# First raw-semaphore version of the conditional channel mix, split-precision feed-forward matmul and per-batch LoRA, with dynamic loops on five engines

A Trainium2 kernel in raw Bass, reviewed for correctness before it was run.

## The reference

~~~python
import numpy as np
import jax
import jax.numpy as jnp
def _softmax(x, axis=-1):
    return jax.nn.softmax(x, axis=axis)
def _gelu(x):
    return jax.nn.gelu(x, approximate=True)
def _silu(x):
    return jax.nn.silu(x)
def _sigmoid(x):
    return jax.nn.sigmoid(x)
def _layernorm(x, axis=-1, eps=1e-05):
    m = jnp.mean(x, axis=axis, keepdims=True)
    v = jnp.var(x, axis=axis, keepdims=True)
    return (x - m) / jnp.sqrt(v + eps)
def _scatter_add(tgt, idx, src, axis=0):
    return tgt.at[idx].add(src)
def _segment_sum(src, seg, n):
    return jax.ops.segment_sum(src, seg, n)
kernel_name = 'mk_adaln_ffn_d1_seqx_r4_7d5846'
def setup_inputs(seed: int=0):
    np.random.seed(seed)
    _w = jnp.asarray
    def _rec_inputs():
        import jax
        import jax.numpy as jnp
        _rk = jax.random.key(seed)
        x = -0.000125 + 0.9999 * jax.random.normal(jax.random.fold_in(_rk, 1), (64, 64, 1024), jnp.float32)
        _lenS = 64 - jax.random.randint(jax.random.fold_in(_rk, 7), (64,), 0, max(1, 64 // 4) + 1, jnp.int32)
        _lenS2 = 64 - jax.random.randint(jax.random.fold_in(_rk, 8), (64,), 0, max(1, 64 // 4) + 1, jnp.int32)
        cond_128 = 0.0061147 + 1.02565 * jax.random.normal(jax.random.fold_in(_rk, 11), (64, 128), jnp.float32)
        return (x, cond_128)
    x, cond_128 = _rec_inputs()
    def _L0_cond_setup():
        import jax, jax.numpy as jnp
        import numpy as np
        K = 8
        T = 1.0
        D_EMBD = 128
        IN_C = 64
        OUT_C = 64
        BS = 32
        H = 1024
        HID = 128
        key = jax.random.key(seed)
        ks = jax.random.split(key, 10)
        s = lambda fan_in: 1.0 / np.sqrt(fan_in)
        return {'x': jax.random.normal(ks[0], (BS, IN_C, H), dtype=jnp.float32), 'embedding': jax.random.normal(ks[1], (BS, D_EMBD), dtype=jnp.float32), 'W0': jax.random.normal(ks[2], (D_EMBD, HID), dtype=jnp.float32) * s(D_EMBD), 'b0': jnp.zeros((HID,), dtype=jnp.float32), 'W1': jax.random.normal(ks[3], (HID, HID), dtype=jnp.float32) * s(HID), 'b1': jnp.zeros((HID,), dtype=jnp.float32), 'W2': jax.random.normal(ks[4], (HID, K), dtype=jnp.float32) * s(HID), 'b2': jnp.zeros((K,), dtype=jnp.float32), 'weight': jax.random.normal(ks[5], (K, OUT_C, IN_C, 1), dtype=jnp.float32) * s(IN_C), 'bias_k': jax.random.normal(ks[6], (K, OUT_C), dtype=jnp.float32) * 0.1}
    _L0_cond_all = _L0_cond_setup()
    _L0_cond_in = {k: v for k, v in _L0_cond_all.items() if k in ('W0', 'b0', 'W1', 'b1', 'W2', 'b2', 'weight', 'bias_k')}
    del _L0_cond_all
    def _L0_ffn_setup():
        import jax, jax.numpy as jnp
        import numpy as np
        LORA_RANK = 16
        LORA_ALPHA = 16
        LORA_SCALE = LORA_ALPHA / LORA_RANK
        key = jax.random.key(seed)
        k1, k2, k3, k4, k5 = jax.random.split(key, 5)
        B, S, D_IN, D_OUT, N_LORA, R = (8, 512, 1024, 1024, 3, LORA_RANK)
        std = 1.0 / np.sqrt(D_IN)
        x = jax.random.normal(k1, (B, S, D_IN), dtype=jnp.float32)
        weight = jax.random.truncated_normal(k2, -3.0, 3.0, (D_OUT, D_IN), dtype=jnp.float32) * std
        bias = jax.random.normal(k3, (D_OUT,), dtype=jnp.float32) * 0.01
        lora_A = jax.random.normal(k4, (N_LORA, R, D_IN), dtype=jnp.float32) * std
        lora_B = jax.random.normal(k5, (N_LORA, D_OUT, R), dtype=jnp.float32) * 0.02
        lora_start_indices = jnp.arange(4, dtype=jnp.int64) * 2
        return {'x': x, 'weight': weight, 'bias': bias, 'lora_A': lora_A, 'lora_B': lora_B, 'lora_start_indices': lora_start_indices}
    _L0_ffn_all = _L0_ffn_setup()
    _L0_ffn_in = {k: v for k, v in _L0_ffn_all.items() if k in ('weight', 'bias', 'lora_A', 'lora_B', 'lora_start_indices')}
    del _L0_ffn_all
    return {'x': x, 'cond_128': cond_128, 'L0_cond_W0': _L0_cond_in['W0'], 'L0_cond_b0': _L0_cond_in['b0'], 'L0_cond_W1': _L0_cond_in['W1'], 'L0_cond_b1': _L0_cond_in['b1'], 'L0_cond_W2': _L0_cond_in['W2'], 'L0_cond_b2': _L0_cond_in['b2'], 'L0_cond_weight': _L0_cond_in['weight'], 'L0_cond_bias_k': _L0_cond_in['bias_k'], 'L0_ffn_weight': _L0_ffn_in['weight'], 'L0_ffn_bias': _L0_ffn_in['bias'], 'L0_ffn_lora_A': _L0_ffn_in['lora_A'], 'L0_ffn_lora_B': _L0_ffn_in['lora_B'], 'L0_ffn_lora_start_indices': _L0_ffn_in['lora_start_indices']}
def reference(x, cond_128, L0_cond_W0, L0_cond_b0, L0_cond_W1, L0_cond_b1, L0_cond_W2, L0_cond_b2, L0_cond_weight, L0_cond_bias_k, L0_ffn_weight, L0_ffn_bias, L0_ffn_lora_A, L0_ffn_lora_B, L0_ffn_lora_start_indices):
    import jax
    import jax.numpy as jnp
    def _L0_cond_ref(x, embedding, W0, b0, W1, b1, W2, b2, weight, bias_k):
        import jax, jax.numpy as jnp
        import numpy as np
        K = 8
        T = 1.0
        D_EMBD = 128
        IN_C = 64
        OUT_C = 64
        BS = 32
        H = 1024
        HID = 128
        h = jax.nn.gelu(embedding @ W0 + b0, approximate=False)
        h = jax.nn.gelu(h @ W1 + b1, approximate=False)
        att = jax.nn.softmax((h @ W2 + b2) / T, axis=-1)
        agg_w = jnp.einsum('bk,koi->boi', att, weight[..., 0])
        agg_b = att @ bias_k
        out = jnp.einsum('boi,bih->boh', agg_w, x) + agg_b[:, :, None]
        return out
    def _L0_ffn_ref(x, weight, bias, lora_A, lora_B, lora_start_indices):
        import jax, jax.numpy as jnp
        import numpy as np
        LORA_RANK = 16
        LORA_ALPHA = 16
        LORA_SCALE = LORA_ALPHA / LORA_RANK
        y = jnp.einsum('bsd,od->bso', x, weight) + bias
        B = x.shape[0]
        seg = jnp.searchsorted(lora_start_indices, jnp.arange(B), side='right') - 1
        adapter_idx = jnp.clip(seg - 1, 0, lora_A.shape[0] - 1)
        A = lora_A[adapter_idx]
        Bw = lora_B[adapter_idx]
        lo = jnp.einsum('bsr,bor->bso', jnp.einsum('bsd,brd->bsr', x, A), Bw) * LORA_SCALE
        use_lora = (seg > 0)[:, None, None]
        return y + jnp.where(use_lora, lo, jnp.zeros((), dtype=y.dtype))
    x = x + _L0_ffn_ref(_L0_cond_ref(x, cond_128, L0_cond_W0, L0_cond_b0, L0_cond_W1, L0_cond_b1, L0_cond_W2, L0_cond_b2, L0_cond_weight, L0_cond_bias_k), L0_ffn_weight, L0_ffn_bias, L0_ffn_lora_A, L0_ffn_lora_B, L0_ffn_lora_start_indices)
    return x
_drawn_inputs = setup_inputs
def setup_inputs(seed=0):
    import zlib
    import numpy as np
    out = dict(_drawn_inputs(seed))
    spreads = {'L0_cond_b0': (0.0, 0.593), 'L0_cond_b1': (0.0, 0.343), 'L0_cond_b2': (0.0, 0.315)}
    factors = {'L0_ffn_bias': 6.031}
    for name, (base, spread) in spreads.items():
        noise = np.random.default_rng([zlib.crc32(name.encode()), seed]).standard_normal(out[name].shape)
        drawn = base * np.exp(spread * noise) if base else spread * noise
        out[name] = jnp.asarray(drawn.astype(out[name].dtype))
    for name, factor in factors.items():
        out[name] = (out[name] * factor).astype(out[name].dtype)
    return out
~~~

## The kernel

A first version; none has passed the check yet.

The kernel computes x + FFN(cond(x)) over 32 tiles of two batches each. A small MLP with softmax builds a block-diagonal mixing matrix per tile. The mixed tile is produced already transposed, then split into float32r high and low parts for a three-product matmul against a split weight. The LoRA down-projection runs once per two tiles, with a mask that selects the adapter, and the bias rides as a row of ones in the LoRA up-projection. Loads, mixing, splitting, main matmuls and stores are pipelined with four x slots, two output buffers and monotone semaphores, and the middle 24 tiles run in a `Fori` loop.

~~~python
from contextlib import ExitStack
import concourse.bass as bass
from concourse import mybir
BATCH = 64
CHAN = 64
HID = 1024
EMB = 128
NMIX = 8
NLORA = 3
RANK = 16
P = 128
NPAIR = P // CHAN
TILES = BATCH // NPAIR
KC = HID // P
HALF = 512
NH = HID // HALF
LR = NLORA * RANK
LOW = 64
SLOTS = 4
GROUP = 2
GROWS = GROUP * P
BANK_KC = HALF // P
NBANK = KC // BANK_KC
REP = P // NMIX
OG = CHAN // REP
T_CHUNK = 1
def adaln_ffn(nc, x, cond_t, w0, b0, w1, b1, w2, b2, mixw, bias_k, w_t, ffn_bias, lora_a_t, lora_b_t, starts, out):
    F32 = mybir.dt.float32
    F32R = mybir.dt.float32r
    I32 = mybir.dt.int32
    ALU = mybir.AluOpType
    ACT = mybir.ActivationFunctionType
    AX_X = mybir.AxisListType.X
    agg_b_dram = nc.dram_tensor("agg_b_scratch", [BATCH, CHAN], F32, kind="Internal").ap()
    ctx = ExitStack()
    with ctx:
        def sb(name, shape, dt=F32):
            return ctx.enter_context(nc.sbuf_tensor(name, shape, dt))
        def ps(name, shape):
            return ctx.enter_context(nc.psum_tensor(name, shape, F32))
        def sem(name):
            return ctx.enter_context(nc.semaphore(name))
        w_hi = sb("w_hi", [P, KC, HID], F32R)
        w_lo = sb("w_lo", [P, KC, HID], F32R)
        w_stage = sb("w_stage", [P, SLOTS, HID])
        x_tile = sb("x_tile", [P, SLOTS, HID])
        u_hi = sb("u_hi", [P, SLOTS // GROUP, KC, GROWS], F32R)
        u_lo = sb("u_lo", [P, SLOTS // GROUP, KC, GROWS], F32R)
        u_sum = sb("u_sum", [P, NBANK, BANK_KC, P])
        out_tile = sb("out_tile", [P, 2, HID])
        mix_blk = sb("mix_blk", [P, TILES, P])
        agg_b_all = sb("agg_b_all", [P, BATCH * CHAN])
        a_stage = sb("a_stage", [P, KC, LR])
        a_parts = sb("a_parts", [P, KC, P], F32R)
        b_stage = sb("b_stage", [P, HID])
        b_hi = sb("b_hi", [P, HID], F32R)
        b_lo = sb("b_lo", [P, HID], F32R)
        t_low_a = sb("t_low_a", [LR, GROWS])
        t_sum = sb("t_sum", [LR, GROWS])
        t_masked = sb("t_masked", [LR, GROWS])
        t_parts = sb("t_parts", [P, 2, GROWS], F32R)
        cond_sb = sb("cond_sb", [EMB, BATCH])
        w0_sb = sb("w0_sb", [EMB, P])
        w1_sb = sb("w1_sb", [P, P])
        w2_sb = sb("w2_sb", [P, NMIX])
        b0_sb = sb("b0_sb", [P, 1])
        b1_sb = sb("b1_sb", [P, 1])
        b2_sb = sb("b2_sb", [BATCH, NMIX])
        h1 = sb("h1", [P, BATCH])
        h2 = sb("h2", [P, BATCH])
        logits = sb("logits", [BATCH, NMIX])
        top = sb("top", [BATCH, 1])
        neg_top = sb("neg_top", [BATCH, 1])
        expd = sb("expd", [BATCH, NMIX])
        exp_sum = sb("exp_sum", [BATCH, 1])
        exp_inv = sb("exp_inv", [BATCH, 1])
        att_rep = sb("att_rep", [BATCH, REP, NMIX])
        att_t = sb("att_t", [P, BATCH])
        att_diag = sb("att_diag", [P, REP, BATCH])
        diag = sb("diag", [P, REP])
        ident = sb("ident", [BATCH, BATCH])
        mixw_sb = sb("mixw_sb", [P, OG, 2, CHAN])
        bias_k_sb = sb("bias_k_sb", [NMIX, CHAN])
        agg_b_sb = sb("agg_b_sb", [BATCH, CHAN])
        starts_i = sb("starts_i", [LR, 2], I32)
        starts_f = sb("starts_f", [LR, 2])
        batch_i = sb("batch_i", [LR, BATCH], I32)
        batch_f = sb("batch_f", [LR, BATCH])
        want = sb("want", [LR, 2])
        mask_a = sb("mask_a", [LR, BATCH])
        mask_b = sb("mask_b", [LR, BATCH])
        mask = sb("mask", [LR, BATCH])
        out_ps = [[ps(f"out_ps{i}{h}", [P, HALF]) for h in range(NH)] for i in range(2)]
        mix_ps = [ps(f"mix_ps{h}", [P, BANK_KC, P]) for h in range(NBANK)]
        t_ps = ps("t_ps", [P, GROWS])
        cond_ps = ps("cond_ps", [P, HALF])
        setup_ps = [out_ps[0][0], out_ps[0][1], out_ps[1][0], out_ps[1][1]]
        x_in = [sem(f"x_in{s}") for s in range(SLOTS)]
        w_in = [sem(f"w_in{s}") for s in range(SLOTS)]
        cond_in = sem("cond_in")
        w1_in = sem("w1_in")
        w2_in = sem("w2_in")
        mixw_in = sem("mixw_in")
        bias_k_in = sem("bias_k_in")
        starts_in = sem("starts_in")
        a_in = sem("a_in")
        b_in = sem("b_in")
        consts_made = sem("consts_made")
        consts_used = sem("consts_used")
        b_cleared = sem("b_cleared")
        h1_summed = sem("h1_summed")
        h1_ready = sem("h1_ready")
        h2_summed = sem("h2_summed")
        h2_ready = sem("h2_ready")
        logits_summed = sem("logits_summed")
        logits_ready = sem("logits_ready")
        top_ready = sem("top_ready")
        exp_ready = sem("exp_ready")
        soft = sem("soft")
        att_ready = sem("att_ready")
        att_t_summed = sem("att_t_summed")
        att_t_ready = sem("att_t_ready")
        diag_ready = sem("diag_ready")
        agg_b_summed = sem("agg_b_summed")
        agg_b_ready = sem("agg_b_ready")
        agg_b_out = sem("agg_b_out")
        agg_b_in = sem("agg_b_in")
        mixw_summed = sem("mixw_summed")
        mixw_used = sem("mixw_used")
        blk_cleared = sem("blk_cleared")
        blk_even = sem("blk_even")
        blk_odd = sem("blk_odd")
        starts_ready = sem("starts_ready")
        mask_parts = sem("mask_parts")
        mask_ready = sem("mask_ready")
        parts_cleared = sem("parts_cleared")
        w_hi_ready = sem("w_hi_ready")
        w_lo_ready = sem("w_lo_ready")
        a_hi_ready = sem("a_hi_ready")
        a_lo_ready = sem("a_lo_ready")
        b_hi_ready = sem("b_hi_ready")
        b_lo_ready = sem("b_lo_ready")
        mix_done = sem("mix_done")
        u_summed = sem("u_summed")
        u_hi_ready = sem("u_hi_ready")
        u_lo_ready = sem("u_lo_ready")
        t_done = sem("t_done")
        t_low_copied = sem("t_low_copied")
        t_summed = sem("t_summed")
        t_masked_ready = sem("t_masked_ready")
        t_hi_ready = sem("t_hi_ready")
        t_lo_ready = sem("t_lo_ready")
        tile_done = sem("tile_done")
        tile_added = sem("tile_added")
        stored = [sem(f"stored{i}") for i in range(2)]
        block = ctx.enter_context(nc.Block())
        def all_steps(engine, step):
            for s in range(SLOTS):
                step(s, s)
            with engine.Fori(1, TILES // SLOTS - 1) as turn:
                for s in range(SLOTS):
                    step(turn * SLOTS + s, s)
            for s in range(SLOTS):
                step(TILES - SLOTS + s, s)
        def is_first(j, count):
            return isinstance(j, int) and j < count
        def has_next(j):
            return not isinstance(j, int) or j + GROUP < TILES
        def uses_before(j, s, ring):
            return (j - s % ring) // ring if isinstance(j, int) else (j - s % ring) // ring
        @block.sync
        def _(sp):
            sp.dma_start(cond_sb[:], cond_t).then_inc(cond_in, 16)
            sp.dma_start(w0_sb[:], w0).then_inc(cond_in, 16)
            for s in range(GROUP):
                sp.dma_start(x_tile[:, s, :], x[s]).then_inc(x_in[s], 16)
            for c in range(KC):
                if c >= SLOTS:
                    sp.wait_ge(w_hi_ready, c - SLOTS + 1)
                    sp.wait_ge(w_lo_ready, c - SLOTS + 1)
                sp.dma_start(w_stage[:, c % SLOTS, :], w_t[c]).then_inc(w_in[c % SLOTS], 16)
            for s in range(GROUP, SLOTS):
                sp.dma_start(x_tile[:, s, :], x[s]).then_inc(x_in[s], 16)
            def step(j, s):
                sp.wait_ge(tile_added, j + 1)
                sp.dma_start(out[j], out_tile[:, s % 2, :]).then_inc(stored[s % 2], 16)
                if not isinstance(j, int) or j + SLOTS < TILES:
                    sp.dma_start(x_tile[:, s, :], x[j + SLOTS]).then_inc(x_in[s], 16)
            all_steps(sp, step)
            for i in range(2):
                sp.wait_ge(stored[i], 16 * TILES // 2)
        @block.gpsimd
        def _(pool):
            pool.memset(diag[:], 1.0).then_inc(consts_used, 1)
            pool.wait_ge(consts_used, 1)
            pool.affine_select(out=diag[:], in_=diag[:], compare_op=ALU.is_ge, fill=0.0, base=0,
                               pattern=[[-NMIX, REP]], channel_multiplier=1).then_inc(consts_used, 1)
            pool.wait_ge(consts_used, 2)
            pool.affine_select(out=diag[:], in_=diag[:], compare_op=ALU.is_ge, fill=0.0, base=NMIX - 1,
                               pattern=[[NMIX, REP]], channel_multiplier=-1).then_inc(consts_made, 1)
            pool.memset(ident[:], 0.0).then_inc(consts_used, 1)
            pool.wait_ge(consts_used, 3)
            pool.affine_select(out=ident[:], in_=ident[:], compare_op=ALU.not_equal, fill=1.0, base=0,
                               pattern=[[-1, BATCH]], channel_multiplier=1).then_inc(consts_made, 1)
            pool.dma_start(bias_k_sb[:], bias_k).then_inc(bias_k_in, 16)
            pool.memset(mix_blk[:], 0.0).then_inc(blk_cleared, 1)
            pool.wait_ge(blk_cleared, 1)
            pool.memset(a_parts[:].bitcast(F32), 0.0).then_inc(parts_cleared, 1)
            pool.wait_ge(parts_cleared, 1)
            pool.memset(t_parts[32:LOW, :, :].bitcast(F32), 1.0).then_inc(parts_cleared, 1)
            pool.wait_ge(parts_cleared, 2)
            pool.memset(t_parts[P - 32:P, :, :].bitcast(F32), 0.0).then_inc(parts_cleared, 1)
            pool.wait_ge(parts_cleared, 3)
            pool.iota(batch_i[:], [[1, BATCH]], 0, 0).then_inc(consts_made, 1)
            pool.memset(want[:], 1.0).then_inc(consts_used, 1)
            pool.wait_ge(consts_used, 4)
            pool.affine_select(out=want[:, 0:1], in_=want[:, 0:1], compare_op=ALU.is_ge, fill=0.0,
                               base=RANK - 1, pattern=[[0, 1]], channel_multiplier=-1).then_inc(consts_made, 1)
            pool.affine_select(out=want[:, 1:2], in_=want[:, 1:2], compare_op=ALU.is_ge, fill=0.0,
                               base=-RANK, pattern=[[0, 1]], channel_multiplier=1).then_inc(consts_used, 1)
            pool.wait_ge(consts_used, 5)
            pool.affine_select(out=want[:, 1:2], in_=want[:, 1:2], compare_op=ALU.is_ge, fill=0.0,
                               base=2 * RANK - 1, pattern=[[0, 1]], channel_multiplier=-1).then_inc(consts_made, 1)
        @block.scalar
        def _(act):
            act.dma_start(b0_sb[:], b0).then_inc(cond_in, 16)
            act.dma_start(w1_sb[:], w1).then_inc(w1_in, 16)
            act.dma_start(b1_sb[:], b1).then_inc(w1_in, 16)
            act.dma_start(w2_sb[:], w2).then_inc(w2_in, 16)
            act.dma_start(b2_sb[:], b2.to_broadcast([BATCH, NMIX])).then_inc(w2_in, 16)
            for half in range(2):
                act.dma_start(mixw_sb[:, :, half, :], mixw).then_inc(mixw_in, 16)
            act.dma_start(starts_i[:, 0:1], starts[2:3, :].to_broadcast([LR, 1])).then_inc(starts_in, 16)
            act.dma_start(starts_i[0:RANK, 1:2], starts[1:2, :].to_broadcast([RANK, 1])).then_inc(starts_in, 16)
            act.dma_start(starts_i[RANK:LR, 1:2], starts[3:4, :].to_broadcast([LR - RANK, 1])).then_inc(starts_in, 16)
            act.dma_start(a_stage[:], lora_a_t).then_inc(a_in, 16)
            act.wait_ge(b_cleared, 1)
            act.dma_start(b_stage[0:LR, :], lora_b_t).then_inc(b_in, 16)
            act.dma_start(b_stage[LR:LR + 1, :], ffn_bias).then_inc(b_in, 16)
            act.dma_start(b_stage[LOW:LOW + LR, :], lora_b_t).then_inc(b_in, 16)
            act.wait_ge(h1_summed, 1)
            act.activation(h1[:], cond_ps[:, 0:BATCH], ACT.Gelu, bias=b0_sb[:, 0:1]).then_inc(h1_ready, 1)
            act.wait_ge(h2_summed, 1)
            act.activation(h2[:], cond_ps[:, BATCH:2 * BATCH], ACT.Gelu, bias=b1_sb[:, 0:1]).then_inc(h2_ready, 1)
            act.wait_ge(top_ready, 1)
            act.activation(expd[:], logits[:], ACT.Exp, bias=neg_top[:, 0:1],
                           accum_out=exp_sum[:, 0:1]).then_inc(exp_ready, 1)
            act.wait_ge(agg_b_summed, 1)
            act.activation(agg_b_sb[:], cond_ps[0:BATCH, 256:256 + CHAN], ACT.Copy).then_inc(agg_b_ready, 1)
            act.wait_ge(agg_b_ready, 1)
            act.dma_start(agg_b_dram, agg_b_sb[:]).then_inc(agg_b_out, 16)
            act.wait_ge(agg_b_out, 16)
            act.dma_start(agg_b_all[:], agg_b_dram.rearrange("(a b) c -> a (b c)", a=1)
                          .to_broadcast([P, BATCH * CHAN])).then_inc(agg_b_in, 16)
            def w_high(c):
                act.wait_ge(w_in[c % SLOTS], 16 * (c // SLOTS + 1))
                act.activation(w_hi[:, c, :], w_stage[:, c % SLOTS, :], ACT.Copy).then_inc(w_hi_ready, 1)
            def blk_odd_part(n):
                act.wait_ge(mixw_summed, n + 1)
                q, h = n // 2, n % 2
                lo = CHAN + q * REP + h * REP // 2
                act.activation(mix_blk[CHAN:P, :, lo:lo + REP // 2].rearrange("p t o -> p o t"),
                               setup_ps[n % 4][CHAN:P, :].rearrange("p (o t b) -> p o t b", b=2, t=TILES)[:, :, :, 1],
                               ACT.Copy).then_inc(blk_odd, 1)
            act.wait_ge(blk_cleared, 1)
            for n in range(2 * OG):
                w_high(n)
                blk_odd_part(n)
            def u_high(j, s):
                for h in range(NBANK):
                    act.wait_ge(u_summed, NBANK * j + h + 1)
                    act.activation(u_hi[:, s // GROUP, h * BANK_KC:(h + 1) * BANK_KC, (s % GROUP) * P:(s % GROUP + 1) * P],
                                   u_sum[:, h, :, :], ACT.Copy).then_inc(u_hi_ready, 1)
            for j in range(GROUP):
                u_high(j, j)
            act.wait_ge(parts_cleared, 3)
            act.wait_ge(a_in, 16)
            act.activation(a_parts[:, :, 0:LR], a_stage[:], ACT.Copy).then_inc(a_hi_ready, 1)
            act.wait_ge(b_in, 48)
            act.activation(b_hi[:], b_stage[:], ACT.Copy).then_inc(b_hi_ready, 1)
            def step(j, s):
                if s % GROUP == 0:
                    g = j // GROUP if isinstance(j, int) else j // GROUP
                    act.wait_ge(t_done, g + 1)
                    act.activation(t_low_a[:], t_ps[LOW:LOW + LR, :], ACT.Copy).then_inc(t_low_copied, 1)
                    act.wait_ge(t_masked_ready, g + 1)
                    act.activation(t_parts[0:LR, s // GROUP, :], t_masked[:], ACT.Copy).then_inc(t_hi_ready, 1)
                if has_next(j):
                    u_high(j + GROUP, (s + GROUP) % SLOTS)
            all_steps(act, step)
        @block.vector
        def _(dve):
            dve.memset(b_stage[:], 0.0).then_inc(b_cleared, 1)
            def w_low(c):
                dve.wait_ge(w_hi_ready, c + 1)
                dve.tensor_tensor(w_lo[:, c, :], w_stage[:, c % SLOTS, :], w_hi[:, c, :].bitcast(F32),
                                  ALU.subtract).then_inc(w_lo_ready, 1)
            dve.wait_ge(logits_summed, 1)
            dve.wait_ge(w2_in, 32)
            dve.tensor_tensor(logits[:], cond_ps[0:BATCH, 128:128 + NMIX], b2_sb[:], ALU.add).then_inc(logits_ready, 1)
            dve.wait_ge(logits_ready, 1)
            dve.reduce_max(top[:], logits[:], AX_X).then_inc(soft, 1)
            dve.wait_ge(soft, 1)
            dve.tensor_scalar(neg_top[:], top[:], -1.0, None, ALU.mult).then_inc(top_ready, 1)
            dve.wait_ge(exp_ready, 1)
            dve.reciprocal(exp_inv[:], exp_sum[:]).then_inc(soft, 1)
            dve.wait_ge(soft, 2)
            dve.tensor_scalar(att_rep[:], expd[:].unsqueeze(1).to_broadcast([BATCH, REP, NMIX]),
                              exp_inv[:, 0:1], None, ALU.mult).then_inc(att_ready, 1)
            dve.wait_ge(att_t_summed, 1)
            dve.tensor_copy(att_t[:], cond_ps[:, 192:192 + BATCH]).then_inc(att_t_ready, 1)
            dve.wait_ge(consts_made, 5)
            dve.wait_ge(att_t_ready, 1)
            dve.tensor_tensor(att_diag[:], att_t[:].unsqueeze(1).to_broadcast([P, REP, BATCH]),
                              diag[:].unsqueeze(2).to_broadcast([P, REP, BATCH]), ALU.mult).then_inc(diag_ready, 1)
            w_low(0)
            dve.wait_ge(starts_in, 48)
            dve.tensor_copy(starts_f[:], starts_i[:]).then_inc(starts_ready, 1)
            dve.tensor_copy(batch_f[:], batch_i[:]).then_inc(starts_ready, 1)
            dve.wait_ge(starts_ready, 2)
            dve.tensor_scalar(mask_a[:], batch_f[:], starts_f[:, 0:1], want[:, 0:1], ALU.is_lt, ALU.is_equal).then_inc(mask_parts, 1)
            dve.tensor_scalar(mask_b[:], batch_f[:], starts_f[:, 1:2], want[:, 1:2], ALU.is_lt, ALU.is_equal).then_inc(mask_parts, 1)
            dve.wait_ge(mask_parts, 2)
            dve.tensor_tensor(mask[:], mask_a[:], mask_b[:], ALU.mult).then_inc(mask_ready, 1)
            dve.wait_ge(blk_cleared, 1)
            for n in range(2 * OG):
                dve.wait_ge(mixw_summed, n + 1)
                q, h = n // 2, n % 2
                lo = q * REP + h * REP // 2
                dve.tensor_copy(mix_blk[0:CHAN, :, lo:lo + REP // 2].rearrange("p t o -> p o t"),
                                setup_ps[n % 4][0:CHAN, :].rearrange("p (o t b) -> p o t b", b=2, t=TILES)[:, :, :, 0]).then_inc(blk_even, 1)
                if n in (1, 3, 5):
                    w_low(n // 2 + 1)
            def u_sums(j, s):
                for h in range(NBANK):
                    dve.wait_ge(mix_done, NBANK * j + h + 1)
                    if not is_first(j, 1):
                        dve.wait_ge(u_lo_ready, NBANK * (j - 1) + h + 1)
                    rows = agg_b_all[:, bass.ts(j, P)].unsqueeze(1).to_broadcast([P, BANK_KC, P])
                    dve.tensor_tensor(u_sum[:, h, :, :], mix_ps[h][:], rows, ALU.add).then_inc(u_summed, 1)
            def u_lows(j, s):
                for h in range(NBANK):
                    dve.wait_ge(u_hi_ready, NBANK * j + h + 1)
                    part = (slice(None), s // GROUP, slice(h * BANK_KC, (h + 1) * BANK_KC),
                            slice((s % GROUP) * P, (s % GROUP + 1) * P))
                    dve.tensor_tensor(u_lo[part], u_sum[:, h, :, :], u_hi[part].bitcast(F32),
                                      ALU.subtract).then_inc(u_lo_ready, 1)
            dve.wait_ge(agg_b_in, 16)
            for j in range(GROUP):
                u_sums(j, j)
                u_lows(j, j)
            for c in range(SLOTS, KC):
                w_low(c)
            dve.wait_ge(a_hi_ready, 1)
            dve.tensor_tensor(a_parts[:, :, LOW:LOW + LR], a_stage[:], a_parts[:, :, 0:LR].bitcast(F32),
                              ALU.subtract).then_inc(a_lo_ready, 1)
            dve.wait_ge(b_hi_ready, 1)
            dve.tensor_tensor(b_lo[:], b_stage[:], b_hi[:].bitcast(F32), ALU.subtract).then_inc(b_lo_ready, 1)
            def add_x(j, s):
                dve.wait_ge(tile_done, j + 1)
                if not is_first(j, 2):
                    dve.wait_ge(stored[s % 2], (j // 2) * 16 if isinstance(j, int) else (j - s % 2) * 8)
                for h in range(NH):
                    cols = slice(h * HALF, (h + 1) * HALF)
                    last = dve.tensor_tensor(out_tile[:, s % 2, cols], out_ps[s % 2][h][:], x_tile[:, s, cols], ALU.add)
                last.then_inc(tile_added, 1)
            def step(j, s):
                if not is_first(j, 1):
                    add_x(j - 1, (s - 1) % SLOTS)
                if s % GROUP == 0:
                    g = j // GROUP
                    dve.wait_ge(t_low_copied, g + 1)
                    if not is_first(j, 1):
                        dve.wait_ge(t_masked_ready, g)
                        dve.wait_ge(t_lo_ready, g)
                    dve.tensor_tensor(t_sum[:], t_ps[0:LR, :], t_low_a[:], ALU.add).then_inc(t_summed, 1)
                    dve.wait_ge(t_summed, g + 1)
                    own = mask[:, bass.ts(j // GROUP, GROUP * NPAIR)].unsqueeze(2).to_broadcast([LR, GROUP * NPAIR, CHAN])
                    dve.tensor_tensor(t_masked[:].rearrange("p (b c) -> p b c", c=CHAN),
                                      t_sum[:].rearrange("p (b c) -> p b c", c=CHAN), own,
                                      ALU.mult).then_inc(t_masked_ready, 1)
                    dve.wait_ge(t_hi_ready, g + 1)
                    dve.tensor_tensor(t_parts[LOW:LOW + LR, s // GROUP, :], t_masked[:],
                                      t_parts[0:LR, s // GROUP, :].bitcast(F32), ALU.subtract).then_inc(t_lo_ready, 1)
                if has_next(j):
                    u_sums(j + GROUP, (s + GROUP) % SLOTS)
                    u_lows(j + GROUP, (s + GROUP) % SLOTS)
            all_steps(dve, step)
            add_x(TILES - 1, SLOTS - 1)
        @block.tensor
        def _(pe):
            pe.wait_ge(cond_in, 48)
            pe.matmul(cond_ps[:, 0:BATCH], w0_sb[:], cond_sb[:], start=True, stop=True).then_inc(h1_summed, 1)
            pe.wait_ge(w1_in, 32)
            pe.wait_ge(h1_ready, 1)
            pe.matmul(cond_ps[:, BATCH:2 * BATCH], w1_sb[:], h1[:], start=True, stop=True).then_inc(h2_summed, 1)
            pe.wait_ge(w2_in, 32)
            pe.wait_ge(h2_ready, 1)
            pe.matmul(cond_ps[0:BATCH, 128:128 + NMIX], h2[:], w2_sb[:], start=True, stop=True).then_inc(logits_summed, 1)
            pe.wait_ge(consts_made, 2)
            pe.wait_ge(att_ready, 1)
            pe.matmul(cond_ps[:, 192:192 + BATCH], att_rep[:].rearrange("b g k -> b (g k)"), ident[:],
                      start=True, stop=True).then_inc(att_t_summed, 1)
            pe.wait_ge(att_t_ready, 1)
            pe.wait_ge(bias_k_in, 16)
            pe.matmul(cond_ps[0:BATCH, 256:256 + CHAN], att_t[0:NMIX, :], bias_k_sb[:],
                      start=True, stop=True).then_inc(agg_b_summed, 1)
            pe.wait_ge(mixw_in, 32)
            pe.wait_ge(diag_ready, 1)
            for n in range(2 * OG):
                if n >= 4:
                    pe.wait_ge(blk_even, n - 3)
                    pe.wait_ge(blk_odd, n - 3)
                q, h = n // 2, n % 2
                pe.matmul(setup_ps[n % 4][:], mixw_sb[:, q, :, :].rearrange("p a i -> p (a i)"),
                          att_diag[:, h * REP // 2:(h + 1) * REP // 2, :].rearrange("p g b -> p (g b)"),
                          start=True, stop=True).then_inc(mixw_summed, 1)
            def mix_chunk(j, s, c):
                h, k = c // BANK_KC, c % BANK_KC
                if k == 0:
                    if c == 0:
                        if isinstance(j, int):
                            pe.wait_ge(x_in[s], 16 * (j // SLOTS + 1))
                        else:
                            pe.wait_ge(x_in[s], (j - s + SLOTS) * (16 // SLOTS))
                    if not is_first(j, 1):
                        pe.wait_ge(u_summed, NBANK * (j - 1) + h + 1)
                mm = pe.matmul(mix_ps[h][:, k, :], x_tile[:, s, c * P:(c + 1) * P], mix_blk[:, j, :],
                               start=True, stop=True)
                if k == BANK_KC - 1:
                    mm.then_inc(mix_done, 1)
            pe.wait_ge(blk_even, 2 * OG)
            pe.wait_ge(blk_odd, 2 * OG)
            for j in range(GROUP):
                for c in range(KC):
                    mix_chunk(j, j, c)
            def main_chunk(s, c, first_tile):
                lhs = (slice(None), s // GROUP, c, slice((s % GROUP) * P, (s % GROUP + 1) * P))
                if first_tile:
                    pe.wait_ge(w_hi_ready, c + 1)
                    pe.wait_ge(w_lo_ready, c + 1)
                for u_part, w_part in ((u_hi, w_hi), (u_hi, w_lo), (u_lo, w_hi)):
                    for h in range(NH):
                        pe.matmul(out_ps[s % 2][h][:], u_part[lhs], w_part[:, c, h * HALF:(h + 1) * HALF],
                                  start=(c == 0 and u_part is u_hi and w_part is w_hi), stop=False)
            def lora_down(g, parity):
                if not isinstance(g, int) or g > 0:
                    pe.wait_ge(t_summed, g)
                else:
                    pe.wait_ge(a_hi_ready, 1)
                    pe.wait_ge(a_lo_ready, 1)
                pe.wait_ge(u_lo_ready, NBANK * GROUP * (g + 1))
                for c in range(KC):
                    for u_part in (u_hi, u_lo):
                        mm = pe.matmul(t_ps[:], a_parts[:, c, :], u_part[:, parity, c, :],
                                       start=(c == 0 and u_part is u_hi), stop=(c == KC - 1 and u_part is u_lo))
                mm.then_inc(t_done, 1)
            def lora_up(j, s, first_tile):
                if first_tile:
                    pe.wait_ge(b_hi_ready, 1)
                    pe.wait_ge(b_lo_ready, 1)
                if s % GROUP == 0:
                    pe.wait_ge(t_hi_ready, j // GROUP + 1)
                    pe.wait_ge(t_lo_ready, j // GROUP + 1)
                lhs = t_parts[:, s // GROUP, (s % GROUP) * P:(s % GROUP + 1) * P]
                for part in (b_hi, b_lo):
                    for h in range(NH):
                        mm = pe.matmul(out_ps[s % 2][h][:], lhs, part[:, h * HALF:(h + 1) * HALF],
                                       start=False, stop=part is b_lo)
                mm.then_inc(tile_done, 1)
            def step(j, s):
                first_tile = is_first(j, 1)
                pe.wait_ge(u_lo_ready, NBANK * (j + 1))
                if not is_first(j, 2):
                    pe.wait_ge(tile_added, j - 1)
                for c in range(KC):
                    main_chunk(s, c, first_tile)
                    if c == T_CHUNK and s % GROUP == 0:
                        lora_down(j // GROUP, s // GROUP)
                    if c < KC // 2 and has_next(j):
                        for m in range(2):
                            mix_chunk(j + GROUP, (s + GROUP) % SLOTS, 2 * c + m)
                lora_up(j, s, first_tile)
            all_steps(pe, step)
def kernel(**inputs):
    import numpy as np
    import concourse.bacc as bacc
    from concourse.bass_utils import run_bass_kernel_spmd
    def layout(a, shape, axes):
        return np.ascontiguousarray(np.transpose(np.reshape(a, shape), axes))
    i = {name: np.asarray(a) for name, a in inputs.items()}
    arrays = {
        "x": i["x"].reshape(TILES, P, HID),
        "cond_t": layout(i["cond_128"], (BATCH, EMB), (1, 0)),
        "w0": i["L0_cond_W0"],
        "b0": i["L0_cond_b0"].reshape(P, 1),
        "w1": i["L0_cond_W1"],
        "b1": i["L0_cond_b1"].reshape(P, 1),
        "w2": i["L0_cond_W2"],
        "b2": i["L0_cond_b2"].reshape(1, NMIX),
        "mixw": layout(i["L0_cond_weight"], (NMIX, OG, REP, CHAN), (2, 0, 1, 3)).reshape(P, OG, CHAN),
        "bias_k": i["L0_cond_bias_k"],
        "w_t": layout(i["L0_ffn_weight"], (HID, KC, P), (1, 2, 0)),
        "ffn_bias": i["L0_ffn_bias"].reshape(1, HID),
        "lora_a_t": layout(i["L0_ffn_lora_A"], (LR, KC, P), (2, 1, 0)),
        "lora_b_t": layout(i["L0_ffn_lora_B"], (NLORA, HID, RANK), (0, 2, 1)).reshape(LR, HID),
        "starts": i["L0_ffn_lora_start_indices"].reshape(NLORA + 1, 1),
    }
    arrays = {name: np.ascontiguousarray(a) for name, a in arrays.items()}
    nc = bacc.Bacc("TRN2", target_bir_lowering=False, num_devices=1)
    args = {name: nc.dram_tensor(f"in_{name}", a.shape, mybir.dt.from_np(a.dtype), kind="ExternalInput").ap()
            for name, a in arrays.items()}
    out = nc.dram_tensor("out", (TILES, P, HID), mybir.dt.float32, kind="ExternalOutput").ap()
    adaln_ffn(nc, out=out, **args)
    r = run_bass_kernel_spmd(nc, [{f"in_{name}": a for name, a in arrays.items()}], core_ids=[0])
    return r.results[0]["out"].reshape(BATCH, CHAN, HID)
~~~

## The check

The check is the build for the chip, then a run in the instruction-level simulator with its race detector on. The run must end, and the outputs must be finite and agree with the reference within bounds. The ways it can end:

A. it passes
B. a data race: two accesses to the same memory (SBUF, PSUM or DRAM) that nothing orders, a PSUM bank conflict among them
C. a semaphore race: a wait that different increments can meet, or an increment or clear that is not ordered with a wait and can change what the wait sees
D. deadlock or hang: instructions wait on each other for ever, whether the build finds the cycle, the simulator stops, or the run times out
E. NaN or inf turns up in an output or on the way
F. wrong values: finite, but they differ from the reference by more than the check allows
G. a read of memory that was never written or still holds another tile's data, or an access out of bounds
H. the build refuses the kernel: no space, an operand or instruction that the hardware rules do not allow, or a check of the builder such as low-precision accumulation
I. the chip stops the program with an error

## The review, before the run

**Space.** The SBUF tensors sum to about 210,400 bytes per partition, against about 212,992 usable. This is tight, but it fits. PSUM takes 4 + 2 full banks, the 1 KiB `t_ps` and the 2 KiB `cond_ps`. Even if `cond_ps` started directly after `t_ps`, no matmul output slice would cross a bank.

**x slots and stores.** SP reloads slot s only after `sp.wait_ge(tile_added, j + 1)`. That follows DVE's `tile_done` wait, and so every PE read of the slot. `x_in[s]` therefore has one load outstanding, and `(j - s + SLOTS) * (16 // SLOTS)` equals 16·(j // SLOTS + 1) for the tile j being mixed. For dynamic tile 3, `(j - s % 2) * 8` gives 16, the one earlier store of that buffer. The final wait of 256 equals 16 stores of 16.

**Weights.** Load c ≥ 4 waits for `w_hi_ready` and `w_lo_ready` at c−3, which frees its slot. `w_high(7)` needs `w_low(3)`, which runs at DVE n=5. That needs `mixw_summed` 6, whose PE wait is blk ≥ 2, so no cycle forms.

**u path.**
- `mix_ps[h]` is rewritten after `u_summed` of the previous tile.
- `u_sum[:, h]` is rewritten after `u_lo_ready`, which follows ACT's read.
- `u_hi`/`u_lo` of tile j+2 replace tile j−2. Their producers follow `mix_done` from PE step j, later in PE order than all reads of j−2.

**LoRA path.**
- `lora_down(g)` waits for `t_summed` ≥ g. DVE reaches that only after `t_low_copied`, so both readers of `t_ps` are finished.
- `t_parts` has two slots, and group g−2's reads precede `t_done` of g.
- Rows 48–63 hold ones against the bias row and zero rows. Rows 112–127 are zero, and every row is written before use.

**Output banks.** `pe.wait_ge(tile_added, j - 1)` frees the banks of tile j−2. Their setup aliases are freed by `blk_even` and `blk_odd` at 8. `start` is set once per bank, and the interleaved groups use other banks.

**Deadlock.** PE step j needs DVE step j−1, which needs only PE step j−1's mix and step j−2's completion. The `Fori` covers j = 4..27, prefetches reach at most 29 for u and 31 for x, and the tail is static.

**Mapping and mask.** With starts 0, 2, 4, 6 the mask selects 2≤b<4, 4≤b<6 and b≥6 for the three adapters, as the reference does. The `(r k)` order of `mixw` agrees with `diag` and `att_rep`, and the batch index 2t+b agrees with the rearranges.

**Same-engine reads.** `mask_ready` is never waited for. However, the later `blk_even` increments on DVE reach PE and return through `mix_done` before `mask` is read. In `add_x` only the second add signals, which relies on in-order DVE completion.

**PSUM sharing.** ACT and DVE may read the same `setup_ps` bank at the same time, on partitions 64–127 and 0–63. The Trainium skill's page "PSUM — Partial Sum Buffer" places the collision at bank × 32-partition quadrant, so these reads are disjoint. A checker that looked at the bank alone would object.

**Operand rules.** Each DVE instruction has at most one PSUM input, and two SBUF inputs start in the same quadrant. Partition starts of the compute operands are 0, 32, 64 or 96 with legal spans.

**Numerics.** The dropped low·low product is negligible. Softmax subtracts the maximum, and the exact `Gelu` matches `approximate=False`.

**Least trusted place.** `pool.memset(a_parts[:].bitcast(F32), 0.0)` and the two `t_parts` memsets write float32 into tensors that matmuls read as float32r. The values 0 and 1 are exact, so the arithmetic is safe. A builder that demands rounded float32r producers could still refuse them. The symbolic `j // GROUP` in waits and slices is the second build risk.

Chances: A 64%, B 8%, C 3%, D 3%, E 1%, F 4%, G 2%, H 14%, I 1%.

Forecast: A

## The result

The version passed the check.

## Why

The pass shows that the build accepted the kernel, the race detector was quiet and the outputs were within bounds. No earlier try and no run with a part left out is shown. The reasons below are read from the code, and every slip named is not run.

**LoRA down-projection.** `lora_down` reads `u_part[:, parity, c, :]`, the rows of both tiles of a group. The step's own `pe.wait_ge(u_lo_ready, NBANK * (j + 1))` covers only tile j: for tile 2 it asks for 6. The line `pe.wait_ge(u_lo_ready, NBANK * GROUP * (g + 1))` asks for 8 at group 1, which includes tile 3. Without that line, nothing orders PE's read of tile 3 after its last writes.

**Reuse of `t_ps`.** ACT copies rows 64–111 first. DVE waits for `t_low_copied`, then reads rows 0–47 and increments `t_summed`. `pe.wait_ge(t_summed, g)` therefore covers both readers. A second path also orders this: `lora_up` of the previous group has already made PE wait for `t_lo_ready`, which DVE increments after both reads. A wait on `t_low_copied` by itself would not cover DVE's read.

**x slots.** `sp.wait_ge(tile_added, j + 1)` stands before both the store and the reload `x[j + SLOTS]`. The residual add is the last reader of the slot, and it follows `tile_done`. A reload issued ahead of that wait would race with the add.

**Output buffers.** Across the static and dynamic parts the store counts agree. The static form gives `(j // 2) * 16` = 208 at tile 27. The dynamic form `(j - s % 2) * 8` would give the same 208 there: 13 earlier stores of buffer 1. It uses the slot of the tile being added, because the caller passes `(s - 1) % SLOTS`. Passing `s` would select the other `out_ps` pair and the other `out_tile` half.

**Recycled u halves.** Tile j+2 takes the place of tile j−2. Its writers wait, through `u_summed`, for `mix_done` from PE's step j. PE has already read tile j−2 by then, in its main chunks and in `lora_down`. Mixing four tiles ahead, into the place of the tile that PE is reading, would lose this order.

**Scratch in DRAM.** `act.wait_ge(agg_b_out, 16)` stands between the write of `agg_b_dram` and the broadcast read of it. Issue order on the same engine would not be a substitute.

**Shared semaphores.** Several DMAs increment `cond_in`, `starts_in` and `b_in`, but each wait asks for the full 48. A wait for 16 on one of them could be met by another transfer.

**Setup banks.** ACT and DVE can read one `setup_ps` bank together, on partitions 64–127 and 0–63. These are different quadrants, and the check raised no conflict.

**Bias row.** Row 48 of `t_parts` stays 1.0 from the memset of rows 32–63, because ACT later writes only rows 0–47. `b_stage` holds the bias in row 48 and zeros in rows 49–63, so the other rows of ones add nothing.

**Space.** Adding the declarations gives about 210,200 bytes per partition before any padding, against about 212,992 usable. A third 4,096-byte `out_tile` buffer would not fit by this count.

The result does not show how far the outputs were from the bounds, or whether the three-product split is needed to meet them. It also does not show which waits are redundant. `mask_ready` is incremented and never waited for; `mask` is ordered by longer paths, such as the one through `blk_even` and `mix_done`.

## On a chip

The simulator pass leaves open the chip's accuracy in the `Gelu` and `Exp` activations and the float32r products, and nothing shown measures these for this kernel. The simultaneous ACT and DVE reads of one bank rest on the Trainium skill's page "PSUM — Partial Sum Buffer", which reports different quadrants running clean on trn2. That the first add in `add_x` is covered by the increment on the second rests on in-order VectorE completion, which this result does not test on silicon.

## The review in hindsight

The forecast was right. What decided it was the tracing of the main reused buffers back to their last readers, with the dynamic wait values worked out for a real tile. The review also found that `mask_ready` is never waited for, and it closed that point with the path through `blk_even` and `mix_done` instead of stopping at the unused semaphore. Its two build risks, the float32 memsets into float32r tensors and the symbolic `j // GROUP`, were both accepted.

One step is incomplete. The deadlock paragraph says DVE step j−1 "needs only PE step j−1's mix and step j−2's completion". On even steps DVE also waits for `t_low_copied`, which comes from `lora_down` of the same PE step, and PE's `lora_up` then waits for DVE's `t_lo_ready` of that same step. This is a round trip inside one step.

It is safe because `lora_down` comes at `c == T_CHUNK`, before `lora_up` in PE's order, and because the waits that PE meets up to `lora_down` in step j need DVE work from step j−1 or earlier, and none from step j. The review's own reason does not cover that, although the conclusion stands.

## What to carry to other kernels

When a ring buffer is filled ahead, name the last reader of the old contents and find the wait that the new writer inherits from it, including readers that span more than one entry, as a grouped matmul does. Where the same step runs with integer and symbolic indices, evaluate both wait formulas at the seam and compare them with the count of earlier increments. When several DMAs in flight together share a semaphore, check that the wait asks for their full total. In a deadlock check, include round trips between two engines within one step, and confirm that each engine's code issues the request before it waits for the reply.
